# A change to a kernel

A Trainium2 kernel in raw Bass. Each change is traced through the code before it is run; then its result is given, and at the end why.

## The inputs

From the reference program:

~~~python
kernel_name = 'mk_flamingo_gated_d2_seqx_r8_9b3e4b'
~~~

The reference program's inputs, by name, type and shape:

~~~text
x: float32 [16, 128, 256]
ctx_2048: float32 [16, 128, 256]
mask_BxS2_if1: int32 [16, 128]
g_xattn: float32 [2]
g_ffn: float32 [2]
L0_xattn_ln_w: float32 [256]
L0_xattn_ln_b: float32 [256]
L0_xattn_wq: float32 [2048, 256]
L0_xattn_wq_scale: float32 []
L0_xattn_q_in_scale: float32 [256]
L0_xattn_wqx: float32 [2048, 256]
L0_xattn_wqx_scale: float32 []
L0_xattn_qx_in_scale: float32 [256]
L0_xattn_wk: float32 [1024, 256]
L0_xattn_wk_scale: float32 []
L0_xattn_k_in_scale: float32 [256]
L0_xattn_wv: float32 [1024, 256]
L0_xattn_wv_scale: float32 []
L0_xattn_v_in_scale: float32 [256]
L0_xattn_w_kv_x: float32 [2048, 256]
L0_xattn_qln_w: float32 [128]
L0_xattn_qln_b: float32 [128]
L0_xattn_kln_w: float32 [128]
L0_xattn_kln_b: float32 [128]
L0_xattn_qxln_w: float32 [128]
L0_xattn_qxln_b: float32 [128]
L0_xattn_kxln_w: float32 [128]
L0_xattn_kxln_b: float32 [128]
L0_xattn_wproj: float32 [256, 4096]
L0_xattn_proj_w_scale: float32 []
L0_xattn_proj_in_scale: float32 []
L0_xattn_proj_smooth: float32 [4096]
L0_ffn_gate_w: float32 [704, 256]
L0_ffn_up_w: float32 [704, 256]
L0_ffn_down_w: float32 [256, 704]
L0_ffn_gate_s: float32 [704]
L0_ffn_up_s: float32 [704]
L0_ffn_down_s: float32 [256]
L1_xattn_w_q: float32 [256, 256]
L1_xattn_w_k: float32 [64, 256]
L1_xattn_w_v: float32 [64, 256]
L1_xattn_w_o: float32 [256, 256]
L1_xattn_b_o: float32 [256]
L1_ffn_w_gate: float32 [256, 8]
L1_ffn_w1: float32 [8, 256, 1024]
L1_ffn_w2: float32 [8, 1024, 256]
~~~

## The kernel

This version passes the check below. Parts that the changes do not touch are left out, as marked.

~~~python
from contextlib import ExitStack
import numpy as np
import concourse.bass as bass
from concourse import mybir
F32 = mybir.dt.float32
FR = mybir.dt.float32r
BF16 = mybir.dt.bfloat16
I32 = mybir.dt.int32
U32 = mybir.dt.uint32
U16 = mybir.dt.uint16
ALU = mybir.AluOpType
ACT = mybir.ActivationFunctionType
AX = mybir.AxisListType.X
NB = 16
S = 128
H = 256
NT = NB * S
EPS = 1e-5
G = 8
# ... lines 20 to 49 left out
def build(nc, x, xctxT, maskT, maskrow, small, wqT, wqxT, wkT, wvT, wkvT, smooth, wprojT, gateT, upT, downT, downs,
# ... lines 51 to 53 left out
    with ctx:
# ... lines 55 to 59 left out
            def sb(name, shape, dt=F32):
                return stack.enter_context(nc.sbuf_tensor(name, shape, dt))
# ... lines 62 to 64 left out
        PA = psum("PA", [128, 1024])
        B1 = psum("B1", [128, 512])
        B2 = psum("B2", [128, 512])
        SS = psum("SS", [128, 512])
        PO = psum("PO", [128, 2, 512])
        PC = psum("PC", [128, 512])
        PT = PC[:, 256:512].bitcast(BF16)
        POa, POb = PO[:, 0, :], PO[:, 1, :]
        PAh = [PA[:, 0:512], PA[:, 512:1024]]
        sb = sbt(ctx)
# ... lines 75 to 81 left out
        ZX = sb("ZX", [128, 2, 2, NT])
        XF = ZX[:, 0]
# ... lines 84 to 88 left out
        half = sb("half", [128, 12])
# ... lines 90 to 113 left out
        def scaled(v, src, dst, bs, signal=None):
# ... lines 115 to 125 left out
        sb = sbt(att0)
# ... lines 127 to 135 left out
        sb = sbt(early)
# ... lines 137 to 139 left out
        sb = sbt(att0)
        PH1 = sb("PH1", [128, 4, H], FR)
# ... lines 142 to 186 left out
            sem(n) for n in ("S", "mx", "ST", "ex", "LO", "y0", "ys", "rb", "T2", "rt", "C", "add"))
# ... lines 188 to 221 left out
        def sp_proj_weights(sp, g):
            sp.wait_ge(s_w3, 2 * g + 2)
            sp.wait_ge(s_wl, 2 * g + 2)
            for part in range(2):
                r0 = 2048 * part + 256 * g
                sp.dma_start(WR[:, 512 * part:512 * part + 512].rearrange("p (c n) -> p c n", c=2),
                             wprojT[r0:r0 + 256, :].rearrange("(c p) n -> p c n", p=128)).then_inc(s_w, 16)
        def sp_smooth(sp, g):
# ... lines 230 to 233 left out
            for part in range(2):
                r0 = 2048 * part + 256 * g
# ... lines 236 to 463 left out
        def act_expo(a, i):
            a.wait_ge(s_ST, i + 1)
            a.activation(PP[i % 2], SS[:], ACT.Exp, scale=SC0).then_inc(s_ex, 1)
        def act_turned(a, i):
            a.wait_ge(s_T2, i + 1)
            a.activation(RT[:], PT, ACT.Copy).then_inc(s_rt, 1)
        def act_copy_square(a, i):
# ... lines 471 to 479 left out
            a.activation(V[i % 7][:, :, 0:128], PA[:, 512:1024].rearrange("p (z d) -> p z d", d=128)[:, ::3, :],
                         ACT.Copy).then_inc(s_vev, 1)
        def act_turn_z(a, q4):
            for c, bank in ((0, B1), (1, B2)):
                a.wait_ge(s_tz, 2 * q4 + c + 1)
                a.activation(XF[:, c, 512 * q4:512 * q4 + 512], bank[:], ACT.Copy).then_inc(s_xf, 1)
# ... lines 486 to 531 left out
        def dve_quad_round(v, q4, n):
# ... lines 533 to 539 left out
            v.scalar_tensor_tensor(out=s_[:], in0=m[:], scalar=QMIN, in1=s_[:], op0=ALU.max, op1=ALU.subtract).then_inc(s_qs, 1)
# ... lines 541 to 559 left out
        def dve_weights_lower(v, c):
            v.wait_ge(s_wh, c + 1)
            v.tensor_tensor(WL[0][:, c], raws(0)[c][:, 0:768], WH[0][:, c], ALU.subtract).then_inc(s_wl, 1)
        def dve_maximum(v, i):
            v.wait_ge(s_S, i + 1)
            v.tensor_reduce(mx[i % 2][:], SS[:].rearrange("p (h d) -> p h d", d=128), AX, ALU.max).then_inc(s_mx, 1)
# ... lines 566 to 679 left out
        def pool_context(p, i):
# ... lines 681 to 683 left out
            p.tensor_tensor(CL[:, c, ts], CR[:], CH[:, c, ts], ALU.subtract).then_inc(s_ctx, 1)
# ... lines 685 to 703 left out
        def pool_weights_lower(p, g, c):
            p.wait_ge(s_wh, 2 * g + c + 1)
            p.tensor_tensor(WL[g % 2][:, c], raws(g)[c][:, 0:768], WH[g % 2][:, c], ALU.subtract).then_inc(s_wl, 1)
        def pool_weights_thirds(p, g, c):
# ... lines 708 to 710 left out
            for part in range(3):
# ... lines 712 to 714 left out
                else:
                    t.then_inc(*ps.up())
                    p.wait_ge(*ps.at())
                    p.tensor_tensor(r, r, W3[g % 2][:, c, part], ALU.subtract).then_inc(*ps.up())
                    p.wait_ge(*ps.at())
        def pool_weights_proj(p, g):
            p.wait_ge(s_ph, g + 1)
            p.tensor_tensor(PLo[g % 2][:].rearrange("p c n -> p (c n)"), WR[:], PH[g % 2][:].rearrange("p c n -> p (c n)"),
                            ALU.subtract).then_inc(s_pl, 1)
        def pool_rstd(p, i):
            j, h = divmod(i, 2)
            if h:
# ... lines 727 to 730 left out
                p.tensor_tensor(yy[j % 2][:], v_, half[:], ALU.pow).then_inc(s_rstd, 1)
        def pool_rounded(p, i):
            p.wait_ge(s_ys, i + 1)
            p.tensor_tensor(RB[i % 2][:], YS[:], M[:], ALU.subtract).then_inc(s_rb, 1)
        def pool_attention_0(p):
# ... lines 736 to 739 left out
            p.memset(half[:], -0.5).then_inc(*ps.up())
# ... lines 741 to 744 left out
            for q4 in range(4):
                p.wait_ge(s_zm, q4 + 1)
                p.tensor_tensor(rt[:, 1, 4 * q4:4 * q4 + 4], rt[:, 0, 4 * q4:4 * q4 + 4], half[:, 0:4], ALU.pow).then_inc(
# ... lines 748 to 785 left out
        sb = sbt(ctx)
# ... lines 787 to 796 left out
        sb = sbt(kv_stack)
        K6 = sb("K6", [128, G, NT], BF16)
# ... lines 799 to 802 left out
        BO = sb("BO", [128, H])
        qsc = nc.dram_tensor("qsc", [3, H, NT], BF16, kind="Internal").ap()
        ksc = nc.dram_tensor("ksc", [3, 64, NT], BF16, kind="Internal").ap()
# ... lines 806 to 809 left out
        sb = sbt(ffn0)
        WQ = sb("WQ", [128, 2, H])
        T16 = sb("T16", [128, 4096])
        DW = sb("DW", [128, NI, H])
# ... lines 814 to 824 stand in the diff
        WV = sb("WV", [128, 2, 64])
        CT = [T16[:, 1024 * i:1024 * i + 1024].rearrange("p (c n) -> p c n", c=2) for i in range(2)]
        KS = [T16[0:64, 2048 + 768 * i:2816 + 768 * i].bitcast(BF16).rearrange("p (z n) -> p z n", z=3) for i in range(2)]
        RK = HD[1][:].rearrange("p n t -> p (n t)")[0:64, NT:NT + 512]
        caus = sb("caus", [128, 128])
        mcol = sb("mcol", [128, NB], I32)
        mrow = HD[1][:].rearrange("p n t -> p (n t)")[:, 0:NT].bitcast(I32)
        mrf = mrow.bitcast(F32)
        bank = {0: (SS, POa), 1: (POb, PC)}
        s_f, s_gh, s_gl0, s_gl1, s_fd, s_dw = (sem(n) for n in ("f", "gh", "gl0", "gl1", "fd", "dw"))
        s_xh, s_xld, s_xlp = (sem(n) for n in ("xh", "xld", "xlp"))
        s_gate, s_up, s_silu, s_hd, s_down, s_fx = (sem(n) for n in ("gate", "up", "silu", "hd", "down", "fx"))
# ... lines 837 to 841 left out
        s_qtt, s_qxt, s_qp, s_qpa, s_qr, s_ql = (sem(n) for n in ("qtt", "qxt", "qp", "qpa", "qr", "ql"))
        s_qst = [sem(f"qst{i}") for i in range(4)]
# ... lines 844 to 850 left out
        def sp_feed_forward_0(sp):
# ... lines 852 to 857 left out
            sp.dma_start(DS[:], downs.broadcast_to([128, H])).then_inc(s_fd, 16)
# ... lines 859 to 863 left out
            sp.dma_start(mrow, maskrow.broadcast_to([128, NT])).then_inc(s_row, 16)
            sp.dma_start(mcol[:], maskT).then_inc(s_row, 16)
            sp.dma_start(BO[:], bo.broadcast_to([128, H])).then_inc(s_row, 16)
# ... lines 867 to 876 left out
            for half in range(2):
                sp.dma_start(K6[64 * half + 48:64 * half + 49, :, :].rearrange("o g (b t) -> o (g b) t", t=128),
                             ones1[:]).then_inc(s_kg, 16)
                for z in range(NP):
                    r0 = 64 * half + 8 * z
                    sp.dma_start(K6[r0:r0 + 8, :, :], ksc[KPART[z]].rearrange("(g d) t -> d g t", d=8)).then_inc(s_kg, 16)
# ... lines 883 to 889 stand in the diff
                pe.wait_ge(s_silu, i - 1)
                pe.wait_ge(s_hd, i - 1)
            for w, ps_, done, ready in zip((0, 1), bank[i % 2], (s_gate, s_up), (s_gl0, s_gl1)):
# ... lines 893 to 900 stand in the diff
            q4, j = divmod(b, 4)
            ps_ = (B1, B2)[b % 2]
            if b == 0:
                pe.wait_ge(s_dw, 1)
                pe.wait_ge(s_xf, 8)
            if j == 0:
                pe.wait_ge(s_hd, NI * q4 + NI)
            if b >= 2:
                pe.wait_ge(s_fx, b - 1)
            for n in range(NI):
                m = 128 if n < 5 else 64
                t = pe.matmul(ps_[:, 0:H], HD[q4 % 2][0:m, n, 128 * j:128 * j + 128], DW[0:m, n, :], start=n == 0,
                              stop=n == NI - 1)
            t.then_inc(s_down, 1)
        def pe_keys_values(pe, q4):
# ... lines 916 to 922 left out
            for c in range(2):
                t = pe.matmul(PAh[0][0:64, :], WK[:, c, :], ct[:, c, :], start=c == 0, stop=c == 1)
            t.then_inc(s_kk, 1)
            for j in range(4):
                for c in range(2):
                    t = pe.matmul(PAh[1][:, 64 * j:64 * j + 64], ct[:, c, 128 * j:128 * j + 128], WV[:, c, :], start=c == 0,
                                  stop=c == 1)
            t.then_inc(s_kv, 1)
        def pe_last_turn(pe):
            pe.wait_ge(s_lnorm, layer_norm_count(1, 3))
            for c, ps_ in ((0, B1), (1, B2)):
                for j in range(4):
# ... lines 935 to 943 stand in the diff
                pe.wait_ge(s_kr, 4)
                pe.wait_ge(s_kvr, 4)
# ... lines 946 to 953 stand in the diff
                for j in range(4):
                    t = pe.transpose(ps_[:, 128 * j:128 * j + 128], z_of(4 * q4 + j)[:, 128 * c:128 * c + 128], identf[:])
                t.then_inc(s_qtt, 1)
        def pe_query_proj(pe, q4):
            if q4 == 0:
                pe.wait_ge(s_wq, 16)
            if q4 == 2:
# ... lines 961 to 967 stand in the diff
                    t = pe.matmul(ps_, WQ[:, c, 128 * ti:128 * ti + 128], XF[:, c, 512 * q4:512 * q4 + 512], start=c == 0,
                                  stop=c == 1)
                t.then_inc(s_qp, 1)
        def pe_feed_forward_0(pe):
            after_attention_0(pe)
            for q4 in range(4):
                for n in range(NI):
# ... lines 975 to 979 left out
                    if q4 > 1 and n == 3:
# ... lines 981 to 993 stand in the diff
            a.wait_ge(s_gate, i + 1)
            if i >= 2:
                a.wait_ge(s_hd, i - 1)
            a.activation(SG[i % 2][0:m, :], bank[i % 2][0][0:m, :], ACT.Silu,
                         scale=sm[0:m, AT["gate_s"] + n:AT["gate_s"] + n + 1]).then_inc(s_silu, 1)
        def act_keys_values(a, q4):
# ... lines 1000 to 1003 left out
            a.activation(ks[:, 0, :], PAh[0][0:64, :], ACT.Copy).then_inc(s_ka, 1)
            a.wait_ge(s_kr, q4 + 1)
            a.activation(ks[:, 1, :], RK, ACT.Copy).then_inc(s_ka, 1)
            a.wait_ge(s_kv, q4 + 1)
            a.activation(VS[:, 4 * q4:4 * q4 + 4, :, 0:8], PAh[1][:, 0:256].rearrange("p (b g d) -> p b g d", g=G, d=8),
                         ACT.Copy).then_inc(s_kvr, 1)
        def act_last_turn(a):
            for c, ps_ in ((0, B1), (1, B2)):
                a.wait_ge(s_tz, 6 + c + 1)
                a.activation(XF[:, c, 1536:2048], ps_[:], ACT.Copy).then_inc(s_xf, 1)
            act_parts(a, 3)
        def act_query_turn(a, q4):
            for c, ps_ in enumerate(turn_banks(q4)):
                a.wait_ge(s_qtt, 2 * q4 + c + 1)
                if q4 == 0 and c == 0:
# ... lines 1019 to 1034 stand in the diff
            after_attention_0(a)
            a.wait_ge(s_f, 32)
            for n in range(2):
                a.activation(GH[:, n], GR[:, n], ACT.Copy).then_inc(s_gh, 1)
            for q4 in range(3):
                act_parts(a, q4)
            for q4 in range(4):
                for n in range(NI):
# ... lines 1043 to 1047 left out
                    if q4 > 1 and n == 3:
                        act_query_turn(a, q4 - 2)
                    if q4 > 1 and n == 5:
                        act_query_proj(a, q4 - 2)
# ... lines 1052 to 1058 stand in the diff
            v.wait_ge(s_up, i + 1)
            v.wait_ge(s_silu, i + 1)
            if q4 >= 2 and n == 0:
                v.wait_ge(s_down, 4 * (q4 - 1))
            v.scalar_tensor_tensor(out=HD[q4 % 2][0:m, n, :], in0=bank[i % 2][1][0:m, :],
                                   scalar=sm[0:m, AT["up_s"] + n:AT["up_s"] + n + 1], in1=SG[i % 2][0:m, :], op0=ALU.mult,
                                   op1=ALU.mult).then_inc(s_hd, 1)
        def dve_keys_values(v, q4):
# ... lines 1067 to 1070 left out
            v.tensor_tensor(RK, PAh[0][0:64, :], ks[:, 0, :], ALU.subtract).then_inc(s_kr, 1)
            v.wait_ge(s_ka, 2 * q4 + 2)
            v.tensor_tensor(ks[:, 2, :], RK, ks[:, 1, :], ALU.subtract).then_inc(s_kl, 1)
# ... lines 1074 to 1086 left out
        def dve_layer_root(v, q4):
            root_input(v, range(4 * q4, 4 * q4 + 4))
        def dve_layer_scale(v, layer, q4):
            v.wait_ge(s_lroot, layer_root_count(layer, q4))
            scaled(v, xr, z_of, range(4 * q4, 4 * q4 + 4), s_lnorm)
        def dve_down(v, b):
            v.wait_ge(s_down, b + 1)
# ... lines 1094 to 1104 stand in the diff
            after_attention_0(v)
            v.wait_ge(s_gh, 1)
            v.tensor_tensor(GL[:, 0], GR[:, 0], GH[:, 0], ALU.subtract).then_inc(s_gl0, 1)
# ... lines 1108 to 1112 left out
            v.tensor_tensor(DW[:, 0:5, :], DW[:, 0:5, :], DS[:].unsqueeze(1).broadcast_to([128, 5, H]), ALU.mult)
            v.tensor_tensor(DW[0:64, 5, :], DW[0:64, 5, :], DS[0:64, :], ALU.mult).then_inc(s_dw, 1)
            for q4 in range(4):
                for n in range(NI):
# ... lines 1117 to 1121 left out
                    if q4 == 0 and n == 0:
                        dve_layer_root(v, 3)
                    if q4 == 0 and n == 1:
                        dve_layer_scale(v, 1, 3)
                    if q4 > 1 and n == 1:
# ... lines 1127 to 1133 stand in the diff
        def pool_query_stores(p, q4):
            for ti in range(2):
                p.wait_ge(s_ql, 2 * q4 + ti + 1)
                p.dma_start(qsc[:, 128 * ti:128 * ti + 128, 512 * q4:512 * q4 + 512].rearrange("a f t -> f a t"),
                            QS2[q4 % 2][:, ti]).then_inc(s_qst[q4], 16)
# ... lines 1139 to 1145 stand in the diff
            after_attention_0(p)
            p.wait_ge(s_gh, 2)
            p.tensor_tensor(GL[:, 1], GR[:, 1], GH[:, 1], ALU.subtract).then_inc(s_gl1, 1)
# ... lines 1149 to 1153 left out
            p.wait_ge(*ps.at())
            p.affine_select(out=caus[:], in_=caus[:], compare_op=ALU.is_ge, fill=NEG, base=0, pattern=[[-1, 128]],
# ... lines 1156 to 1185 stand in the diff
        trif = ti[:].bitcast(F32)
        OT = [B1, B2]
        TR = [SS, PC]
        STB = PO[:].rearrange("p a n -> p (a n)")
# ... lines 1190 to 1194 left out
        s_mt, s_mte = sem("mt"), sem("mte")
# ... lines 1196 to 1201 left out
            i = (n - first) // k
            return i if n >= first and (n - first) % k == 0 and i < limit else None
# ... lines 1204 to 1209 stand in the diff
            return tile[:].rearrange("p (a k) (u c) -> p a (k u) c", a=2, u=2)[:, :, ::3, o:o + 9]
        def sp_next_rows(sp, k):
            sp.wait_ge(s_lnorm, 8 + k + 1)
            for b in next_bs[k]:
                sp.dma_start(zrow[128 * b:128 * b + 128, :], z_of(b)).then_inc(s_zr, 16)
# ... lines 1215 to 1221 stand in the diff
                sp.wait_ge(s_qst[q4], 32)
# ... lines 1223 to 1235 stand in the diff
                    sp_maxima(sp, b)
                    if b < 4:
                        sp_queries(sp, 2 + b // 2, b % 2)
                if n == 12:
                    sp.wait_ge(s_down, 16)
                    sp.wait_ge(s_qst[3], 32)
                    sp.dma_start(WO[:], w1o.rearrange("(c p) n -> p c n", p=128)).then_inc(s_wog, 16)
                    sp.dma_start(WG[:], wgate.rearrange("(c p) n -> p c n", p=128)).then_inc(s_wog, 16)
                if n == 40:
                    sp.wait_ge(s_rcp, 6)
                    sp.dma_start(eout[0:NT, :].rearrange("(p r) h -> p (r h)", p=128).rearrange("p (n f) -> p n f", f=128),
                                 trif.unsqueeze(1).broadcast_to([128, NT * H // 128 // 128, 128])).then_inc(s_z, 16)
                if n - 2 in NEXT:
                    sp_next_rows(sp, NEXT[n - 2])
        def pe_raw(pe, i):
            b, g0, tok_ = heads_at(i)
            if i == 0:
                pe.wait_ge(s_qr, 4)
                pe.wait_ge(s_mask, 1)
                pe.wait_ge(s_kg, 16 * 2 * (NP + 1))
            else:
                pe.wait_ge(s_mx, N + i)
            if i % 16 == 0:
                pe.wait_ge(s_qg[b // 4], 16 * 2 * NP)
            for half in range(2):
                pe.matmul(PAh[half], identb[:], MS[:, b, :].unsqueeze(1).broadcast_to([128, 4, 128]), start=True, stop=False)
            for m in range(8):
# ... lines 1263 to 1269 stand in the diff
            pe.wait_ge(s_mx, N + 4 * b + 4)
# ... lines 1271 to 1277 stand in the diff
        def pe_shifted_1(pe, i):
            b, g0, tok_ = heads_at(i)
            if i % 4 == 0:
                pe.wait_ge(s_mr[b % 2], 32 * (b // 2 + 1))
# ... lines 1282 to 1294 stand in the diff
            u = i // 2
            if i % 4 == 0:
# ... lines 1297 to 1301 left out
            e = g0 // 2
            pe.matmul(OT[u % 2][:], VE[b % 2][:, e, :], PH1[i % 3][:], start=i % 2 == 0, stop=False)
            pe.matmul(OT[u % 2][:], VE[b % 2][:, e, :], PL1[i % 3][:], start=False, stop=False)
            pe.matmul(OT[u % 2][:], VO[b % 2][:, e, :], parity(P1[i % 4], 1), start=False, stop=i % 2 == 1).then_inc(s_LO, 1)
        def pe_turn_1(pe, u):
            b = u // 2
            pe.wait_ge(s_rt, N + u + 1)
            if u % 2 == 0:
                pe.wait_ge(s_mte, min(b + 3, NB))
# ... lines 1311 to 1316 left out
            for j in range(4):
                pp, half = divmod(j, 2)
# ... lines 1319 to 1321 left out
        def pe_out_turn(pe, b):
            pe.wait_ge(s_y0, N + 2 * b + 2)
            pe.wait_ge(s_mte, min(b + 4, NB))
# ... lines 1325 to 1349 left out
        def pe_logits(pe, b):
            pe.wait_ge(s_xt, b + 1)
            if b <= 10:
                pe.wait_ge(s_y0, N + 2 * b + 12)
            for c in range(2):
# ... lines 1355 to 1377 stand in the diff
                if 0 <= n - 8 < N1:
                    pe_shifted_1(pe, n - 8)
# ... lines 1380 to 1385 stand in the diff
                if b is not None:
                    pe_logits(pe, b)
                b = every(n, 4, 17, NB)
                if b is not None:
                    pe_out_turn(pe, b)
                b = every(n, 4, 18, NB)
                if b is not None:
                    pe_out_proj(pe, b)
                b = every(n, 4, 35, NB - 4)
                if b is not None:
# ... lines 1396 to 1403 left out
        def act_max_turned(a, b):
            a.wait_ge(s_mt, b + 1)
            if b >= 2:
                a.wait_ge(s_mr[b % 2], 32 * (b // 2))
            a.activation(MT[b % 2][:], SS[0:32, 256:384], ACT.Copy).then_inc(s_mte, 1)
        def act_expo_1(a, i):
            b = i // 4
            a.wait_ge(s_ST, N + i + 1)
            if i >= 4:
                a.wait_ge(s_LO, N + i - 3)
# ... lines 1414 to 1427 stand in the diff
        def act_out_turn(a, b):
            a.wait_ge(s_ot1, b + 1)
            if b:
                a.wait_ge(s_C, N + b)
            a.activation(AOT[:].rearrange("p c n -> p (c n)"), SS[:, 0:256], ACT.Copy).then_inc(s_oe, 1)
        def act_next_turn(a, b):
            a.wait_ge(s_nt, b + 1)
# ... lines 1435 to 1445 stand in the diff
                    act_out_turn(a, b)
                b = every(n, 4, 36, NB - 4)
                if b is not None:
# ... lines 1449 to 1459 stand in the diff
            for b in range(NB - 4, NB):
                act_next_turn(a, b)
        def dve_maximum_1(v, i):
            b, d = divmod(i, 4)
            v.wait_ge(s_S, N + i + 1)
            if d == 0 and b >= 2:
                v.wait_ge(s_mt, b - 1)
            v.tensor_reduce(mxb[b % 2][:].rearrange("p (h a) -> p h a", h=2)[:, :, 4 * d:4 * d + 4],
                            PA[:].rearrange("p (h a m) -> p h a m", h=2, m=128), AX, ALU.max).then_inc(s_mx, 1)
        def dve_lower(v, i):
            v.wait_ge(s_up1, i + 1)
            v.tensor_tensor(PL1[i % 3][:, 0, :], P1[i % 4][:, 0:256], PH1[i % 3][:, 0, :], ALU.subtract).then_inc(s_lo1, 1)
# ... lines 1472 to 1495 left out
        def dve_next_scale(v, k):
            v.wait_ge(s_lroot, layer_root_count(3, k))
            for b in next_bs[k]:
                t = v.scalar_tensor_tensor(out=z_of(b), in0=X[:, b, :], scalar=mv[:, b, 0:1],
                                           in1=rt[:, 1, b:b + 1].broadcast_to([128, H]), op0=ALU.subtract, op1=ALU.mult)
            t.then_inc(s_lnorm, 1)
        def dve_routing_constants(v):
            v.memset(onesb[:], 1.0)
            v.wait_ge(s_rcp, 1)
            v.tensor_copy(tri[:], trif).then_inc(s_rcd, 1)
# ... lines 1506 to 1533 stand in the diff
                if 0 <= n - 10 < N1:
                    dve_lower(v, n - 10)
                u = every(n, 2, 15, 2 * NB)
                if u is not None:
                    dve_normalise(v, u)
                b = every(n, 4, 38, NB - 4)
                if b is not None:
                    dve_logits(v, b)
                b = every(n, 4, 19, NB)
                if b is not None:
# ... lines 1544 to 1549 stand in the diff
                        dve_next_scale(v, NEXT[n])
                if n - 2 in NEXT and NEXT[n - 2] <= 2:
                    dve_next_scale(v, NEXT[n - 2])
            for b in range(NB - 4, NB):
                dve_logits(v, b)
        def pool_values(p, b):
            if b == 0:
                p.wait_ge(s_kvr, 4)
                p.wait_ge(s_vpz, 1)
            if b >= 2:
                p.wait_ge(s_LO, N + 4 * b - 4)
            ve, vo = (VS[:, b].rearrange("p (a k z) c -> p a k z c", a=2, z=2)[:, :, :, z] for z in range(2))
            hi, lo = (in_slots(VE[b % 2], o) for o in (0, 9))
            p.tensor_copy(hi, ve).then_inc(s_vp, 1)
            p.tensor_copy(in_slots(VO[b % 2], 32), vo).then_inc(s_vp, 1)
            p.wait_ge(s_vp, 3 * b + 1)
            p.tensor_tensor(lo, ve, hi, ALU.subtract).then_inc(s_vp, 1)
# ... lines 1567 to 1575 left out
        def pool_lower(p, i):
            p.wait_ge(s_up1, i + 1)
            p.tensor_tensor(PL1[i % 3][:, 1, :], P1[i % 4][:, 512:768], PH1[i % 3][:, 1, :], ALU.subtract).then_inc(s_lo2, 1)
        def pool_next_root(p, k):
            root_power(p, layer_root_count(3, k), next_bs[k])
        def pool_routing_constants(p):
# ... lines 1582 to 1585 left out
            for n_, (n, base, step, cm) in enumerate(((E, E, -1, 0), (NB, 0, 1, 0), (1, 0, 1, 1), (2 * E, NT, 128, 1))):
                p.wait_ge(s_rcd, n_ + 1)
                p.iota(ti[:, 0:n], pattern=[[step, n]], base=base, channel_multiplier=cm).then_inc(s_rcp, 1)
            p.wait_ge(s_rcd, 5)
            p.memset(trif, 0.0).then_inc(s_rcp, 1)
        def pool_attention_1(p):
            for n in range(N1 + 19):
                if n == 40:
                    pool_routing_constants(p)
                if 0 <= n - 8 < N1:
# ... lines 1596 to 1603 stand in the diff
                    pool_bias(p, b)
                if n in NEXT:
# ... lines 1606 to 1609 left out
        sb = sbt(moe)
# ... lines 1611 to 1694 left out
        def pe_hidden_1(pe, x_, f2):
            i, n = x_ % 2, 4 * x_ + f2
            ps_ = (SS, B1)[n % 2]
# ... lines 1698 to 1700 left out
            if n >= 2:
                pe.wait_ge(s_silu, F24 + n - 1)
# ... lines 1703 to 1709 left out
        def pe_output(pe, x_):
# ... lines 1711 to 1714 left out
            for ff in range(8):
                if ff % 2 == 0:
                    pe.wait_ge(s_hd, F24 + 4 * x_ + ff // 2 + 1)
                for s2 in range(2):
                    ps_ = (B2, PC)[s2]
# ... lines 1720 to 1732 left out
        def act_split_w(a, x_):
            i = x_ % 2
            a.wait_ge(s_e[i], 32 * (x_ // 2 + 1))
            for z in range(2):
# ... lines 1737 to 1739 left out
                a.activation(W1H[i][:].rearrange("p c n -> p (c n)")[:, s_], W1[i][:].rearrange("p c n -> p (c n)")[:, s_],
                             ACT.Copy).then_inc(s_wh, 1)
            for z in range(2):
# ... lines 1743 to 1745 left out
                a.activation(W2H[i][:].rearrange("p c n -> p (c n)")[:, s_], W2[i][:].rearrange("p c n -> p (c n)")[:, s_],
                             ACT.Copy).then_inc(s_wh, 1)
        def act_tokens(a, x_):
# ... lines 1749 to 1751 left out
            a.activation(DH[x_ % 2][:].rearrange("p c s -> p (c s)"), POa, ACT.Copy).then_inc(s_xt, 1)
        def act_gelu(a, x_, f2):
# ... lines 1754 to 1756 left out
            if n >= 2:
                a.wait_ge(s_hd, F24 + n - 1)
            a.activation(hf, (SS, B1)[n % 2][:], GELU).then_inc(s_silu, 1)
            a.wait_ge(s_silu, F24 + n + 1)
            if x_ and f2 == 0:
                a.wait_ge(s_down, F16 + x_)
            a.activation(HH[:, 2 * f2:2 * f2 + 2, :].rearrange("p f s -> p (f s)"), hf, ACT.Copy).then_inc(s_hi, 1)
# ... lines 1764 to 1775 left out
        def dve_routing(v):
            v.tensor_reduce(MX, LG[:], AX, ALU.max).then_inc(*vs.up())
            v.wait_ge(*vs.at())
            v.tensor_tensor(LG[:], LG[:], bc(MX), ALU.subtract).then_inc(s_sub, 1)
# ... lines 1780 to 1811 left out
            v.tensor_tensor(TI[:], TI[:], TU[:], ALU.subtract).then_inc(*vs.up())
# ... lines 1813 to 1823 left out
        def dve_split_w(v, x_):
# ... lines 1825 to 1827 left out
            for z in range(2):
                h, l, r = (w[i][:].rearrange("p c n -> p (c n)")[:, 1024 * z:1024 * z + 1024] for w in (W1H, W1L, W1))
                v.wait_ge(s_wh, F16 + 4 * x_ + z + 1)
                v.tensor_tensor(l, r, h, ALU.subtract).then_inc(s_wl, 1)
        def dve_tokens(v, x_):
# ... lines 1833 to 1836 left out
            v.tensor_tensor(DL[i][:].rearrange("p c s -> p (c s)"), POa, DH[i][:].rearrange("p c s -> p (c s)"),
                            ALU.subtract).then_inc(s_lg, 1)
        def dve_hidden_lower(v, x_, f2):
# ... lines 1840 to 1844 left out
            v.tensor_tensor(hl, HF[n % 2][:].rearrange("p f s -> p (f s)"), hh, ALU.subtract).then_inc(s_hd, 1)
        def dve_output(v, x_):
# ... lines 1847 to 1851 left out
            v.tensor_copy(EO[i][:, 1, :], PC[:, 0:H]).then_inc(s_fx, 1)
# ... lines 1853 to 1881 left out
        def pool_split_w(p, x_):
# ... lines 1883 to 1885 left out
            for z in range(2):
                h, l, r = (w[i][:].rearrange("p c n -> p (c n)")[:, 1024 * z:1024 * z + 1024] for w in (W2H, W2L, W2))
                p.wait_ge(s_wh, F16 + 4 * x_ + z + 3)
                p.tensor_tensor(l, r, h, ALU.subtract).then_inc(s_w3, 1)
# ... lines 1890 to 1977 left out
def kernel(**inputs):
# ... lines 1979 to 1983 left out
    for name in _INS:
        a = np.ascontiguousarray(laid[name])
        arrays[f"in_{name}"] = a
        args.append(nc.dram_tensor(f"in_{name}", a.shape, mybir.dt.from_np(a.dtype), kind="ExternalInput").ap())
    args.append(nc.dram_tensor("out_x", (NB, S, H), F32, kind="ExternalOutput").ap())
# ... lines 1989 to 1991 left out
~~~

## The check

Each version is built for the chip and then run in the instruction-level simulator with its race detector on. The run must end, and the outputs must be finite and agree with the reference within bounds. A version can fail by a data race, a semaphore race, a deadlock, NaN or inf, wrong values, a read of memory that it has not written, or a refusal by the build. The simulator fills memory that was never written with NaN and refuses most reads of bytes that still belong to an earlier tile. The race detector takes semaphore waits and drains, with what follows from them, as order. Queue order serves between TensorE's matmuls and transposes, except in the row-tile case below; on another engine it does not order a compute instruction's write after an earlier compute instruction's read, whatever the distance. It also counts as data races, when nothing orders them, two engines on one PSUM bank and 32-partition quadrant, reads included; two matmuls from different row tiles of one tiling mode into one bank and quadrant; and two Pool instructions in which different Q7 cores both read or both write the same 16 partitions, the cores being counted from each operand's start partition. A wait on an engine's compute instruction covers its earlier compute instructions. Most reads of SBUF or PSUM bytes last written under another tensor's name are refused, padding included.

## Change 1, to the kernel above

~~~diff
--- before.py
+++ after.py
@@ -814,11 +814,13 @@
         DS = sb("DS", [128, H])
         HD = [sb(f"HD{i}", [128, NI, 512]) for i in range(2)]
         GR = HD[0][:].rearrange("p n t -> p (n t)")[:, 0:4 * INTER].rearrange("p (w c n) -> p w c n", w=2, c=2)
-        SG = [sb(f"SG{i}", [128, 512]) for i in range(2)]
-        XH = sb("XH", [128, 2, NT], FR)
-        XL = sb("XL", [128, 2, NT], FR)
+        XH, XL = [], []
+        for q4 in range(4):
+            XH.append(sb(f"XH{q4}", [128, 2, 512], FR))
+            XL.append(sb(f"XL{q4}", [128, 2, 512], FR))
         GH = sb("GH", [128, 2, 2, INTER], FR)
         GL = sb("GL", [128, 2, 2, INTER], FR)
+        SG = [sb(f"SG{i}", [128, 512]) for i in range(2)]
         QS2 = [T16[:, 1536 * i:1536 * i + 1536].bitcast(BF16).rearrange("p (t z n) -> p t z n", t=2, z=3) for i in range(2)]
         RQ = [T16[:, 3072 + 512 * i:3584 + 512 * i] for i in range(2)]
         WK = sb("WK", [128, 2, 64])
@@ -883,7 +885,6 @@
         def pe_gate_up(pe, q4, n):
             i = NI * q4 + n
             m = 128 if n < 5 else 64
-            q = slice(512 * q4, 512 * q4 + 512)
             if n == 0:
                 pe.wait_ge(*((s_xlp if q4 % 2 else s_xld), q4 // 2 + 1))
             if i >= 2:
@@ -893,8 +894,8 @@
                 if i == 0:
                     pe.wait_ge(ready, 1)
                 for c in range(2):
-                    for z, (a, b) in enumerate(((GH, XH), (GL, XH), (GH, XL))):
-                        t = pe.matmul(ps_[0:m, :], a[:, w, c, 128 * n:128 * n + m], b[:, c, q], start=c == 0 and z == 0,
+                    for z, (a, b) in enumerate(((GH, XH[q4]), (GL, XH[q4]), (GH, XL[q4]))):
+                        t = pe.matmul(ps_[0:m, :], a[:, w, c, 128 * n:128 * n + m], b[:, c, :], start=c == 0 and z == 0,
                                       stop=c == 1 and z == 2)
                 t.then_inc(done, 1)
         def pe_down(pe, b):
@@ -935,9 +936,9 @@
                     t = pe.transpose(ps_[:, 128 * j:128 * j + 128], z_of(12 + j)[:, 128 * c:128 * c + 128], identf[:])
                 t.then_inc(s_tz, 1)
         def turn_banks(q4):
-            return (SS[:], POa) if q4 == 2 else (B1[:], B2[:]) if q4 == 3 else PAh
+            return (SS[:], PC[:]) if q4 == 2 else (B1[:], B2[:]) if q4 == 3 else PAh
         def proj_banks(q4):
-            return (POb, PC[:]) if q4 >= 2 else PAh
+            return (POa, POb) if q4 == 2 else (SS[:], PC[:]) if q4 == 3 else PAh
         def pe_query_turn(pe, q4):
             pe.wait_ge(s_lnorm, layer_norm_count(2, q4))
             if q4 == 0:
@@ -946,8 +947,8 @@
             elif q4 == 1:
                 pe.wait_ge(s_qr, 2)
             elif q4 == 2:
-                pe.wait_ge(s_silu, 23)
-                pe.wait_ge(s_hd, 23)
+                pe.wait_ge(s_mte, 1)
+                pe.wait_ge(s_hd, 24)
             else:
                 pe.wait_ge(s_fx, 16)
             for c, ps_ in enumerate(turn_banks(q4)):
@@ -961,7 +962,7 @@
                 pe.wait_ge(s_silu, 24)
                 pe.wait_ge(s_hd, 24)
             if q4 == 3:
-                pe.wait_ge(s_qr, 6)
+                pe.wait_ge(s_mte, 2)
             pe.wait_ge(s_qxt, 2 * q4 + 2)
             for ti, ps_ in enumerate(proj_banks(q4)):
                 for c in range(2):
@@ -981,13 +982,13 @@
                         pe_query_turn(pe, q4 - 2)
                     if q4 > 1 and n == 5:
                         pe_query_proj(pe, q4 - 2)
-                if q4:
+                if q4 in (1, 2):
                     for b in range(4 * q4 - 4, 4 * q4):
                         pe_down(pe, b)
         def act_parts(a, q4):
             q = slice(512 * q4, 512 * q4 + 512)
             a.wait_ge(s_xf, 2 * q4 + 2)
-            a.activation(XH[:, :, q], XF[:, :, q], ACT.Copy).then_inc(s_xh, 1)
+            a.activation(XH[q4][:], XF[:, :, q], ACT.Copy).then_inc(s_xh, 1)
         def act_silu(a, q4, n):
             i = NI * q4 + n
             m = 128 if n < 5 else 64
@@ -1019,16 +1020,16 @@
                     a.wait_ge(s_xld, 2)
                     a.wait_ge(s_xlp, 2)
                 a.activation(XF[:, c, 512 * q4:512 * q4 + 512], ps_, ACT.Copy).then_inc(s_qxt, 1)
-        def act_query_proj(a, q4):
+        def act_query_proj(a, q4, tis=(0, 1)):
             qs = QS2[q4 % 2]
-            if q4 == 0:
+            if q4 == 0 and 0 in tis:
                 a.wait_ge(s_kv, 4)
                 a.wait_ge(s_ks, 64)
-            if q4 >= 2:
+            if q4 >= 2 and 0 in tis:
                 a.wait_ge(s_qst[q4 - 2], 32)
-            for ti, ps_ in enumerate(proj_banks(q4)):
+            for ti in tis:
                 a.wait_ge(s_qp, 2 * q4 + ti + 1)
-                a.activation(qs[:, ti, 0, :], ps_, ACT.Copy).then_inc(s_qpa, 1)
+                a.activation(qs[:, ti, 0, :], proj_banks(q4)[ti], ACT.Copy).then_inc(s_qpa, 1)
                 a.wait_ge(s_qr, 2 * q4 + ti + 1)
                 a.activation(qs[:, ti, 1, :], RQ[ti], ACT.Copy).then_inc(s_qpa, 1)
         def act_feed_forward_0(a):
@@ -1052,7 +1053,7 @@
         def dve_parts(v, q4):
             q = slice(512 * q4, 512 * q4 + 512)
             v.wait_ge(s_xh, q4 + 1)
-            v.tensor_tensor(XL[:, :, q], XF[:, :, q], XH[:, :, q], ALU.subtract).then_inc(s_xld, 1)
+            v.tensor_tensor(XL[q4][:], XF[:, :, q], XH[q4][:], ALU.subtract).then_inc(s_xld, 1)
         def dve_hidden(v, q4, n):
             i = NI * q4 + n
             m = 128 if n < 5 else 64
@@ -1094,11 +1095,11 @@
             v.tensor_tensor(X[:, b, :], (B1, B2)[b % 2][:, 0:H], X[:, b, :], ALU.add).then_inc(s_fx, 1)
             if b % 4 == 3:
                 v.wait_ge(s_fx, b + 1)
-        def dve_query_proj(v, q4):
+        def dve_query_proj(v, q4, tis=(0, 1)):
             qs = QS2[q4 % 2]
-            for ti, ps_ in enumerate(proj_banks(q4)):
+            for ti in tis:
                 v.wait_ge(s_qpa, 4 * q4 + 2 * ti + 1)
-                v.tensor_tensor(RQ[ti], ps_, qs[:, ti, 0, :], ALU.subtract).then_inc(s_qr, 1)
+                v.tensor_tensor(RQ[ti], proj_banks(q4)[ti], qs[:, ti, 0, :], ALU.subtract).then_inc(s_qr, 1)
                 v.wait_ge(s_qpa, 4 * q4 + 2 * ti + 2)
                 v.tensor_tensor(qs[:, ti, 2, :], RQ[ti], qs[:, ti, 1, :], ALU.subtract).then_inc(s_ql, 1)
         def dve_feed_forward_0(v):
@@ -1127,7 +1128,7 @@
                         dve_layer_scale(v, 2, q4 - 2)
                     if q4 > 1 and n == 5:
                         dve_query_proj(v, q4 - 2)
-                if q4:
+                if q4 in (1, 2):
                     for b in range(4 * q4 - 4, 4 * q4):
                         dve_down(v, b)
                     dve_layer_root(v, q4 - 1)
@@ -1139,7 +1140,7 @@
         def pool_parts(p, q4):
             q = slice(512 * q4, 512 * q4 + 512)
             p.wait_ge(s_xh, q4 + 1)
-            p.tensor_tensor(XL[:, :, q], XF[:, :, q], XH[:, :, q], ALU.subtract).then_inc(s_xlp, 1)
+            p.tensor_tensor(XL[q4][:], XF[:, :, q], XH[q4][:], ALU.subtract).then_inc(s_xlp, 1)
         def pool_layer_root(p, layer, q4):
             root_power(p, layer_root_count(layer, q4), range(4 * q4, 4 * q4 + 4))
         def pool_feed_forward_0(p):
@@ -1156,30 +1157,31 @@
                             channel_multiplier=1).then_inc(s_caus, 1)
             pool_parts(p, 3)
             pool_layer_root(p, 2, 0)
+            pool_query_stores(p, 0)
             pool_layer_root(p, 2, 1)
-            pool_query_stores(p, 0)
             pool_query_stores(p, 1)
             pool_layer_root(p, 2, 2)
             pool_layer_root(p, 2, 3)
             pool_query_stores(p, 2)
-            pool_query_stores(p, 3)
         ffn0.close()
         att1 = ExitStack()
         sb = sbt(att1)
-        PH1 = [sb(f"PE1{i}", [128, 2, 256], FR) for i in range(3)]
-        PL1 = [sb(f"PL1{i}", [128, 2, 256], FR) for i in range(3)]
+        WO = sb("WO", [128, 2, H])
+        VE = [sb(f"VE{i}", [128, 4, 128], FR) for i in range(2)]
+        VO0 = sb("VO0", [128, 4, 128])
         OTS = [sb(f"OTS{i}", [128, 512]) for i in range(2)]
         AO = [sb(f"AO{i}", [128, H]) for i in range(2)]
         AOT = sb("AOT", [128, 2, 128])
         rl = sb("rl", [128, 4, 4])
         low = sb("low", [128, 4, 2, 8])
-        WO = sb("WO", [128, 2, H])
         WG = sb("WG", [128, 2, E])
-        VE = [sb(f"VE{i}", [128, 4, 128], FR) for i in range(2)]
-        VO = [sb(f"VO{i}", [128, 4, 128]) for i in range(2)]
+        fill0 = sb("fill0", [128, 672])
+        PH1 = [sb(f"PE1{i}", [128, 2, 256], FR) for i in range(3)]
+        PL1 = [sb(f"PL1{i}", [128, 2, 256], FR) for i in range(3)]
         P1 = [sb(f"P1{i}", [128, 1024]) for i in range(4)]
-        fill = sb("fill", [128, 928])
-        Q6 = sb("Q6", [128, 16, NT], BF16)
+        VO = [VO0, sb("VO1", [128, 4, 128])]
+        fill1 = sb("fill1", [128, 256])
+        Q6 = sb("Q6", [128, 4, 16, 512], BF16)
         mxb = [sb(f"mxb{i}", [128, 32], BF16) for i in range(2)]
         MT = [sb(f"MT{i}", [32, 128], BF16) for i in range(2)]
         ti = sb("ti", [128, 128], I32)
@@ -1204,6 +1206,8 @@
         def heads_at(i):
             b, d = divmod(i, 4)
             return b, 2 * d, slice(128 * b, 128 * b + 128)
+        def of_block(b):
+            return b // 4, slice(128 * (b % 4), 128 * (b % 4) + 128)
         def parity(p1, odd):
             return p1[:].rearrange("p (h n) -> p h n", h=2)[:, :, 256 * odd:256 * odd + 256]
         def in_slots(tile, o):
@@ -1215,7 +1219,7 @@
         def sp_maxima(sp, b):
             sp.wait_ge(s_mte, b + 1)
             for half in range(2):
-                sp.dma_start(Q6[64 * half + 48:64 * half + 49, :, 128 * b:128 * b + 128],
+                sp.dma_start(Q6[64 * half + 48:64 * half + 49, of_block(b)[0], :, of_block(b)[1]],
                              MT[b % 2][16 * half:16 * half + 16, :]).then_inc(s_mr[b % 2], 16)
         def sp_queries(sp, q4, half):
             if half == 0:
@@ -1223,13 +1227,15 @@
             for z in range(NP):
                 r0 = 64 * half + 8 * z
                 src = qsc[QPART[z]].rearrange("(a h d) t -> h d a t", h=2, d=8)[half]
-                sp.dma_start(Q6[r0:r0 + 8, :, 512 * q4:512 * q4 + 512], src[:, :, 512 * q4:512 * q4 + 512]).then_inc(
+                sp.dma_start(Q6[r0:r0 + 8, q4, :, :], src[:, :, 512 * q4:512 * q4 + 512]).then_inc(
                     s_qg[q4], 16)
         def sp_attention_1(sp):
+            sp.wait_ge(s_hd, 12)
+            for half in range(2):
+                sp_queries(sp, 0, half)
             sp.wait_ge(s_hd, 24)
-            for q4 in range(2):
-                for half in range(2):
-                    sp_queries(sp, q4, half)
+            for half in range(2):
+                sp_queries(sp, 1, half)
             for n in range(N1 + 19):
                 b = every(n, 4, 5, NB)
                 if b is not None:
@@ -1263,7 +1269,7 @@
                 half, g2, pp = m % 2, m // 4, m // 2 % 2
                 r = slice(64 * half, 64 * half + 8)
                 o = 128 * (2 * g2 + pp)
-                t = pe.matmul(PAh[half][:, o:o + 128], Q6[r, 2 * (g0 + g2) + pp, tok_], K6[r, g0 + g2, tok_],
+                t = pe.matmul(PAh[half][:, o:o + 128], Q6[r, of_block(b)[0], 2 * (g0 + g2) + pp, of_block(b)[1]], K6[r, g0 + g2, tok_],
                               start=False, stop=m >= 6)
             t.then_inc(s_S, 1)
         def pe_max_turn(pe, b):
@@ -1271,7 +1277,9 @@
             if b:
                 pe.wait_ge(s_mte, b)
             else:
-                pe.wait_ge(s_qxt, 5)
+                pe.wait_ge(s_silu, 23)
+            if b == 2:
+                pe.wait_ge(s_qr, 8)
             if b >= 3:
                 pe.wait_ge(s_y0, N + 2 * b - 5)
             pe.matmul(SS[0:32, 256:384], mxb[b % 2][:], negib[:], start=True, stop=True).then_inc(s_mt, 1)
@@ -1282,13 +1290,13 @@
             if i:
                 pe.wait_ge(s_ex, N + i)
             else:
-                pe.wait_ge(s_qr, 8)
+                pe.wait_ge(s_qr, 6)
             for g2 in range(2):
                 g = g0 + g2
                 for half in range(2):
                     r = slice(64 * half, 64 * half + 8 * NP + 1)
                     o = 512 * half + 256 * g2
-                    t = pe.matmul(STB[:, o:o + 256], K6[r, g, tok_], Q6[r, 2 * g:2 * g + 2, tok_], start=True, stop=True)
+                    t = pe.matmul(STB[:, o:o + 256], K6[r, g, tok_], Q6[r, of_block(b)[0], 2 * g:2 * g + 2, of_block(b)[1]], start=True, stop=True)
             t.then_inc(s_ST, 1)
         def pe_weigh_1(pe, i):
             b, g0, tok_ = heads_at(i)
@@ -1355,23 +1363,14 @@
                 t = pe.matmul(next_bank(b)[:, 256:256 + E], XF[:, c, 128 * b:128 * b + 128], WG[:, c, :], start=c == 0, stop=c == 1)
             t.then_inc(s_lgp, 1)
         def pe_attention_1(pe):
-            pe_down(pe, 12)
-            pe_raw(pe, 0)
-            pe_down(pe, 13)
-            pe_raw(pe, 1)
-            pe_query_turn(pe, 2)
-            pe_down(pe, 14)
-            pe_raw(pe, 2)
-            pe_down(pe, 15)
-            pe_query_proj(pe, 2)
-            pe_raw(pe, 3)
-            pe_raw(pe, 4)
-            pe_query_turn(pe, 3)
-            pe_raw(pe, 5)
-            pe_max_turn(pe, 0)
-            pe_query_proj(pe, 3)
-            pe_raw(pe, 6)
-            pe_raw(pe, 7)
+            for i in range(8):
+                pe_down(pe, 8 + i)
+                if i == 7:
+                    pe_query_proj(pe, 2)
+                pe_raw(pe, i)
+                if i == 5:
+                    pe_max_turn(pe, 0)
+                    pe_query_turn(pe, 2)
             for n in range(8, N1 + 19):
                 if n < N1:
                     pe_raw(pe, n)
@@ -1380,6 +1379,10 @@
                 b = every(n, 4, 5, NB)
                 if b is not None:
                     pe_max_turn(pe, b)
+                if n == 8:
+                    pe_query_turn(pe, 3)
+                if n == 10:
+                    pe_query_proj(pe, 3)
                 if 0 <= n - 11 < N1:
                     pe_weigh_1(pe, n - 11)
                 b = every(n, 4, 37, NB - 4)
@@ -1414,14 +1417,14 @@
             a.activation(P1[i % 4][:], STB, ACT.Exp, bias=mcf[:, b:b + 1], scale=SC1).then_inc(s_ex, 1)
         def act_upper(a, i):
             a.wait_ge(s_sel, i + 1)
-            if i == 0:
-                a.wait_ge(s_qst[2], 32)
-                a.wait_ge(s_qst[3], 32)
             if i >= 3:
                 a.wait_ge(s_LO, N + i - 2)
             a.activation(PH1[i % 3][:], parity(P1[i % 4], 0), ACT.Copy).then_inc(s_up1, 1)
         def act_evac_out(a, u):
             a.wait_ge(s_LO, N + 2 * u + 2)
+            if u == 0:
+                a.wait_ge(s_qst[2], 32)
+                a.wait_ge(s_qst[3], 32)
             if u >= 2:
                 a.wait_ge(s_T2, N + u - 1)
             a.activation(OTS[u % 2][:], OT[u % 2][:], ACT.Copy).then_inc(s_rt, 1)
@@ -1435,11 +1438,9 @@
             a.activation(XF[:, :, 128 * b:128 * b + 128], next_bank(b)[:, 0:256].rearrange("p (c n) -> p c n", c=2),
                          ACT.Copy).then_inc(s_xt, 1)
         def act_attention_1(a):
+            act_max_turned(a, 0)
             act_query_turn(a, 2)
             act_query_proj(a, 2)
-            act_query_turn(a, 3)
-            act_max_turned(a, 0)
-            act_query_proj(a, 3)
             for n in range(8, N1 + 19):
                 b = every(n, 4, 18, NB)
                 if b is not None:
@@ -1449,11 +1450,15 @@
                     act_next_turn(a, b)
                 if 0 <= n - 8 < N1:
                     act_expo_1(a, n - 8)
+                if n == 8:
+                    act_query_turn(a, 3)
                 b = every(n, 4, 5, NB)
                 if b is not None:
                     act_max_turned(a, b)
                 if 0 <= n - 9 < N1:
                     act_upper(a, n - 9)
+                if n in (10, 11):
+                    act_query_proj(a, 3, (n - 10,))
                 u = every(n, 2, 13, 2 * NB)
                 if u is not None:
                     act_evac_out(a, u)
@@ -1506,28 +1511,23 @@
             for n_, dst in enumerate((order[:], bcol[:], pcol[:], spare[:].rearrange("p e z -> p (e z)"))):
                 v.wait_ge(s_rcp, n_ + 2)
                 v.tensor_copy(dst, ti[:, 0:dst.shape[1]]).then_inc(s_rcd, 1)
-        def dve_attention_1(v):
-            dve_down(v, 12)
-            dve_maximum_1(v, 0)
-            dve_layer_scale(v, 2, 2)
-            dve_down(v, 13)
-            dve_maximum_1(v, 1)
-            dve_down(v, 14)
-            dve_maximum_1(v, 2)
-            dve_down(v, 15)
-            dve_layer_root(v, 3)
-            dve_maximum_1(v, 3)
-            dve_layer_scale(v, 2, 3)
-            dve_maximum_1(v, 4)
-            dve_query_proj(v, 2)
-            dve_maximum_1(v, 5)
-            dve_maximum_1(v, 6)
-            dve_query_proj(v, 3)
-            dve_maximum_1(v, 7)
+        def dve_clear_values(v):
+            v.wait_ge(s_qst[2], 32)
             for vp in VE + VO:
                 t = v.tensor_scalar(vp[:].rearrange("p g n -> p (g n)"), identf[:, 0:1].broadcast_to([128, 512]), 0.0, None,
                                     ALU.mult)
             t.then_inc(s_vpz, 1)
+        def dve_attention_1(v):
+            for i in range(8):
+                dve_down(v, 8 + i)
+                if i % 4 == 3:
+                    dve_layer_root(v, 2 + i // 4)
+                if i == 7:
+                    dve_query_proj(v, 2)
+                dve_maximum_1(v, i)
+                if i == 4:
+                    dve_layer_scale(v, 2, 2)
+            dve_layer_scale(v, 2, 3)
             for n in range(8, N1 + 19):
                 if n == 40:
                     dve_routing_constants(v)
@@ -1544,6 +1544,10 @@
                     dve_residual_1(v, b)
                 if n < N1:
                     dve_maximum_1(v, n)
+                if n == 9:
+                    dve_clear_values(v)
+                if n in (10, 11):
+                    dve_query_proj(v, 3, (n - 10,))
                 if n in NEXT:
                     dve_next_root(v, NEXT[n])
                     if NEXT[n] > 2:
@@ -1596,8 +1600,12 @@
                     pool_select(p, n - 8)
                 if 0 <= n - 9 < N1:
                     pool_lower(p, n - 9)
+                if n == 10:
+                    pool_values(p, 0)
+                if n == 12:
+                    pool_query_stores(p, 3)
                 b = every(n, 4, 7, NB)
-                if b is not None:
+                if b:
                     pool_values(p, b)
                 b = every(n, 4, 8, NB)
                 if b is not None:
~~~

### Trace

**Step 1. Hunks.**
- ffn0 tiles: XH and XL become four tensors of 4096 bytes each; SG moves behind GL.
- pe_gate_up, act_parts, dve_parts, pool_parts: index XH[q4], XL[q4].
- turn_banks/proj_banks: turn 2 uses SS, PC; proj 2 POa, POb; proj 3 SS, PC. Waits in pe_query_turn and pe_query_proj change.
- Feed-forward loops: pe_down/dve_down 8..11 leave for attention 1.
- act/dve_query_proj: a `tis` argument.
- pool_feed_forward_0: store 0 before root (2,1); store 3 leaves.
- att1 tiles: new order, VO split, Q6 becomes [128,4,16,512], with of_block.
- sp_attention_1: queries 0 after s_hd 12.
- pe_max_turn, pe_shifted_1, act_upper, act_evac_out: waits change.
- PE, ACT, DVE, Pool attention loops: reordered; dve_clear_values at n=9; pool_values(0) at n=10; store 3 at n=12.

**Step 2. Byte map.** NI=6 and INTER=704 from m=128/64.
ffn0: WQ 0–2048, T16 –18432, DW –24576, DS –25600, HD0 –37888, HD1 –50176, XH0/XL0/XH1/XL1 –66560, XH2..XL3 –82944, GH –94208, GL –105472, SG –109568.
att1: WO 0–2048, VE0, VE1, VO0 –8192, OTS –12288, AO –14336, AOT –15360, rl –15424, low –15680, then WG and fill0. With E=8 (inferred: 2688 bytes of fill0 then end exactly at 18432) PH1 is 18432–24576, PL1 –30720, P1 –47104, VO1 –49152, fill1 –50176, Q6 50176–115712. The old order also summed to 50176, so the footprint is unchanged.

**Step 3. Is Q6 block 0 free at s_hd 12?** Block 0 is 50176–66560, exactly XH0..XL1. `sp.wait_ge(s_hd, 12)` means dve_hidden(11), which waited `s_up, i + 1` = 12; PE's gate-up reads through i=11 are then done. XL1's Pool write precedes by `s_xlp` ≥ 1. The source is covered by `s_qst[q4], 32`. Block 1 lies on XH2..XL3 and waits s_hd 24. Block 2 on GH/GL comes after sp_maxima(0); block 3 on GL, SG and later tiles waits s_qst[3]. The DMA shape is [8,16,512] on both sides; partitions stay in dim 0.

**Step 4. HD with later downs.** dve_hidden at q4=3, n=0 waits s_down ≥ 8, and downs 4..7 are still issued at q4=2. It writes HD1; downs 8..11 read HD0, which no one overwrites before attention. pe_down(12) waits s_hd 24. No circle.

**Step 5. The first eight trips.** PE: down(8), raw(0), … down(13), raw(5), max_turn(0), query_turn(2), down(14), raw(6), down(15), query_proj(2), raw(7).
DVE: down, root 2 at i=3, maximum(4), scale(2,2), …, down(15), root 3, query_proj(2), maximum(7), scale(2,3).
query_turn(2) needs scale(2,2), which needs only Pool root (2,2) after i=3; Pool has passed store 1 (s_ql 4, at q4=3). raw(5) needs s_mx 5, before that scale. ACT takes max_turned(0), turn 2, proj 2 in the same order as PE. DVE's query_proj(2) needs ACT's copy from PE's proj, issued before raw(7), which needs only maximum(6). Everything advances.

**Step 6. PSUM there.** max_turn(0) writes SS; the last gate there is i=22, and `s_silu, 23` closes its read. query_turn(2) writes SS after `s_mte, 1` and PC after `s_hd, 24`. proj 2 writes POa/POb after silu 24 and hd 24. shifted(0) overwrites PO after `s_qr, 6`, and the DVE read follows ACT's through s_qpa.

**Step 7. Turn and projection 3.** Turn 3 at n=8 uses B1, B2 after `s_fx, 16`; weigh(0) writes B1 at n=11, after query_proj(3) waited s_qxt 8. max_turn(1) at n=9 follows s_qxt 6. Proj 3 writes SS, PC after `s_mte, 2`. The next SS writer, max_turn(2) at n=13, has `s_qr, 8`. Is PC closed for pe_turn_1? It waits s_rt, from act_evac_out, which waits s_qst[3], hence s_ql 8 and s_qr 8.

**Step 8. Split tis.** At n=10 ACT copies SS, DVE subtracts after s_qpa 13, ACT copies RQ[0] after s_qr 7, and DVE finishes; n=11 does ti=1 with PC. Only ti 0 waits `s_qst[1]`, and the wait also orders ti 1. The two engines never read one of these banks unordered.

**Step 9. New overlays.** VE0, VE1, VO0 lie on QS2[0] (T16's first 6144 bytes); dve_clear_values waits `s_qst[2], 32`. VO1 lies in HD1; DVE had waited s_down 16. PH1 on DW, PL1 on DS/HD0 and P1 on HD follow s_ST, issued by PE after down(15), so the two waits taken from act_upper are not needed there. OTS/AO lie on QS2[1]: act_evac_out(0) now waits s_qst[3]. AOT, rl, low, WG lie on RQ; the visible WG and WO loads wait s_qst[3], after the last RQ and WQ reads. The rl/low writers are left out; normalisation starts at n=15, behind the evacuation.

**Step 10. Does store 3 block a circle?** Pool n=12 runs select(4), lower(3), then the store. These need expo(4) and upper(3) at ACT n=12, hence LO of weigh(0) at PE n=11, hence pool_values(0) at n=10 and the clear at DVE n=9. shifted(4) needs sp_maxima(1), SP n=9, before SP's s_qst[3] wait at n=12. sp_maxima(2) comes after that wait, but shifted(8) needs it only at n=16. ACT's evacuation waits at n=13, after expo(4) and upper(3). PE n=10 waits s_mte 2, from ACT n=9, fed by PE n=9. No cycle.

**Step 11. Values.** `if b:` drops both None and 0 and pool_values(0) runs once, so s_vp keeps 3b+1. s_vpz covers all four clears on one engine. The matmul operands have 8 or 49 rows and 128 or 256 columns as before; of_block(15) = (3, 384–512) is in range.

**Step 12. Weighing.** The riskiest access is the clear of VE/VO0 over QS2[0], closed by `v.wait_ge(s_qst[2], 32)`; next is OTS over QS2[1], closed in act_evac_out. Unseen lines (select, normalise, bias) and the inferred E leave some doubt. The forecast is a pass.

Verdict before the run: it passes the check (chance of passing: 80 in 100).

### Result

The version passed the check. It also gave the right result on a Trainium2 chip.

## Why change 1 passed

A near version failed with a data race:

~~~text
RaceCondition: Single-core race (core 0)
READ(HD1) without proper synchronization with prior op WRITE(Q6) that updates s_qg0 to 16, but this READ only waited on s_qg0 >= 0. The prior op is SDMA packets on HWDGE queue of SP (qSPDynamicHW) engines 0,1,2,3,4,5,6,7 (#174 on engine 0).
Prior Instruction I-22844 :  SP DMACopy wait:S[s_qst0]>=32 out=[dt.bfloat16@Q6_set:[[32768, 8], [512, 16], [1, 512]]] in=[dt.bfloat16@qsc_set:[[2048, 8], [32768, 16], [1, 512]]] queue=qSPDynamicHW mode=Copy oob_is_err=True cce_op=AluOpType.bypass single_packet=False ant_dge_precooked=True  update:S[s_qg0]+=16
[cut]
~~~

From that version to this one:

~~~diff
--- before.py
+++ after.py
@@ -1176,5 +1176,5 @@
         low = sb("low", [128, 4, 2, 8])
         WG = sb("WG", [128, 2, E])
-        fill0 = sb("fill0", [128, 640])
+        fill0 = sb("fill0", [128, 672])
         PH1 = [sb(f"PE1{i}", [128, 2, 256], FR) for i in range(3)]
         PL1 = [sb(f"PL1{i}", [128, 2, 256], FR) for i in range(3)]
~~~

The easiest place to break is the early Q6 load. `sp.wait_ge(s_hd, 12)` lets `sp_queries(sp, 0, half)` write Q6's first quarter during feed-forward. That wait shows that gate-up 0 to 11 have finished with XH0, XL0, XH1 and XL1. It does not cover the later uses of HD1, which `pe_down` reads for blocks 4 to 7, `dve_hidden` rewrites at q4=3, and `pe_down` reads again for 12 to 15.

So Q6 must not begin below the end of HD1. `fill0 = sb("fill0", [128, 672])` sees to it: with E=8 inferred, fill0 ends at 18432 and Q6 starts at 50176, where HD1 ends. Its first quarter, 16384 bytes, covers exactly those four tensors.

With 640, Q6 starts 128 bytes lower, at 50048, over HD1's last 32 columns of n=5. The message fits: WRITE(Q6), waiting `S[s_qst0]>=32` and updating s_qg0, against READ(HD1) that waited on s_qg0 only to 0. The reader is cut off; likely it is `pe_down(7)` or `pe_down(15)`, the j=3 blocks of HD1. The deciding rule, from the check as stated, is that a DMA's write and another engine's access to overlapping bytes need semaphore order; the code's layout removes the overlap here. The near version on a chip: not run.

The trace in hindsight. Steps 2 and 3 decided it: Q6 from 50176, and block 0 "exactly XH0..XL1", whose reads s_hd 12 closes. Recounted, 672 floats are 2688 bytes and both layouts reach 50176. The byte map rests on "E=8 (inferred)"; the pass and the near failure agree with it but do not prove it. Step 12 named the VE/VO0 clear as riskiest, while the near run shows a tighter margin at the HD1/Q6 border, which step 2 had placed but not singled out. Step 9's "rl/low writers are left out" was an open doubt, and the pass shows no fault there in the simulated run.

To carry over. When a load is moved ahead of the last use of an old layout, add up both layouts to the byte at each end of its destination: a filler 128 bytes short puts the load on a neighbour that its wait does not cover.
